# A change to a kernel

A Trainium2 kernel in raw Bass. Each change is traced through the code before it is run; then its result is given, and at the end why.

## The inputs

From the reference program:

~~~python
kernel_name = 'mk_flamingo_gated_d2_seqx_r2_f53e9f'
~~~

The reference program's inputs, by name, type and shape:

~~~text
x: float32 [8, 512, 512]
ctx_1024: float32 [8, 120, 512]
mask_BxS2_ik0: int32 [8, 120]
g_xattn: float32 [2]
g_ffn: float32 [2]
L0_xattn_W_q: float32 [512, 512]
L0_xattn_W_k: float32 [512, 512]
L0_xattn_W_v: float32 [512, 512]
L0_xattn_W_o: float32 [512, 512]
L0_ffn_Wc: float32 [512, 32, 4]
L0_ffn_bc: float32 [32, 4]
L0_ffn_W1: float32 [32, 4, 512, 32]
L0_ffn_b1: float32 [32, 4, 32]
L0_ffn_W2: float32 [32, 4, 512, 32]
L0_ffn_b2: float32 [32, 4, 512]
L1_xattn_Wq: float32 [512, 512]
L1_xattn_bq: float32 [512]
L1_xattn_Wk: float32 [512, 512]
L1_xattn_bk: float32 [512]
L1_xattn_Wv: float32 [512, 512]
L1_xattn_bv: float32 [512]
L1_xattn_Wo: float32 [512, 512]
L1_xattn_bo: float32 [512]
L1_ffn_W_r: float32 [512, 512]
L1_ffn_W_k: float32 [512, 512]
L1_ffn_W_v: float32 [512, 512]
L1_ffn_mu_r: float32 [512]
L1_ffn_mu_k: float32 [512]
~~~

## The kernel

This version passes the check below. Parts that the changes do not touch are left out, as marked.

~~~python
from collections import namedtuple
from contextlib import ExitStack
import concourse.bass as bass
import numpy as np
from concourse import mybir
ALU = mybir.AluOpType
ACT = mybir.ActivationFunctionType
AX = mybir.AxisListType
F32 = mybir.dt.float32
F32R = mybir.dt.float32r
I32 = mybir.dt.int32
P = 128
# ... lines 13 to 15 left out
C = D // P
# ... lines 17 to 30 left out
def f(ap):
    return ap.bitcast(F32)
# ... lines 33 to 48 left out
             ("a1_x", (X_SPAN, 8 * KB), "f_dif"), ("a1_x", (2 * X_SPAN, 8 * KB), "f_xmkh"),
             ("a1_xth", (-32, 16 * KB + 32), "f_xt f_xmkl"), ("a1_qh", (0, 8 * KB), "f_xmrh"),
             ("a1_ql", (0, 8 * KB), "f_xmrl"), ("a1_bc", (0, 16 * KB), "f_wh2 f_wl2"),
             ("a1_woh", (0, 16 * KB), "f_kh f_kl"), ("a1_ath", (0, 8 * KB), "f_th"), ("a1_atl", (0, 8 * KB), "f_ka f_kk"),
             ("a1_pvs", (0, 4 * KB), "f_tmp"), ("e_b1", (0, 400), "f_mu f_gate f_stats f_mv f_mark f_ve f_rstd")]
HALF = B // 2
Engines = namedtuple("Engines", "sync gpsimd scalar vector tensor")
LN_STEPS = 4
QUERIES_AFTER = {23: (0, 1), 24: (2,), 26: (3,)}
MAXIMA_AFTER = {n: ((n - 24) // 2, (0, 1) if n % 2 == 0 else (2, 3)) for n in range(24, 32)}
MERGE_AT, WEIGHT_AT, NORM_AT, QUERIES_AT, ROWS_AT = 41, 43, 45, (47, 49, 51, 53), 58
MAXIMA_AT = {49 + n: (n // 2, (0, 1) if n % 2 == 0 else (2, 3)) for n in range(8)}
Ahead = namedtuple("Ahead", "load_weights load_first load_keys load_second load_output_weight constants first_norm query_weights_high query_weights_low first_norm_high "
                            "first_norm_low begin_act begin_dve begin_pe")
Begun = namedtuple("Begun", "load_ahead gather emptied evict_act evict_dve on_act chosen")
Behind = namedtuple("Behind", "load act dve pe")
Front = namedtuple("Front", "cleared half_written written groups_read spare_banks banks")
Prepared = namedtuple("Prepared", "load_x load_weight load_constants high_parts low_parts tanh_gate power first_token "
                                  "mixes_low transposed mixes_high stats_first variance_first norm_first mixes_first transposes banks_back")
class Place:
    def __init__(self, nc, start, end):
        self.nc, self.here, self.end, self.at = nc, start, end, {}
    def __call__(self, name, shape, dt=F32):
        at = -(-self.here // 32) * 32
        self.here = at + 4 * int(np.prod(shape[1:]))
        assert self.here <= self.end, (name, self.here - self.end)
        self.at[name] = at
        return self.nc.alloc_sbuf_tensor_at(name, shape, dt, offset=at)
    def over(self, name, shape, other, dt=F32):
        return self.nc.alloc_sbuf_tensor_at(name, shape, dt, offset=self.at[other])
class Steps:
    def __init__(self, eng, sem, base=0):
        self.eng, self.sem, self.base, self.n = eng, sem, base, 0
    def count(self, ins):
        ins.then_inc(self.sem, 1)
        self.n += 1
    def link(self, ins):
        self.count(ins)
        self.eng.wait_ge(self.sem, self.base + self.n)
class Semaphores:
    def __init__(self, nc):
        self.nc, self.held = nc, []
    def __call__(self, name):
        self.held.append(self.nc.alloc_semaphore(name=name))
        return self.held[-1]
    def passed(self, first, last):
        old = self.held[first:last]
        numbers = [s.num for s in old]
        assert numbers == list(range(numbers[0], numbers[-1] + 1))
        del self.held[first:last]
        for s in old:
            self.nc.release_semaphore(s)
        return range(numbers[0], numbers[-1] + 1)
def three_passes(pe, out, lhs, rhs, ready=None, begun=False):
    for c in range(C):
        if ready is not None:
            ready(c)
        (ah, al), (bh, bl) = lhs(c), rhs(c)
        pe.matmul(out, ah, bh, start=(c == 0 and not begun), stop=False)
        pe.matmul(out, ah, bl, start=False, stop=False)
        last = pe.matmul(out, al, bh, start=False, stop=(c == C - 1))
    return last
def keys_and_values(nc, sb, sem, bank, ctx_t, weights, biases, mask, mask_t, x, kh_d, kl_d, v_d, norms_d, following):
    N = B * S2
    HALF = N // 2
    NB, NK, NV, NX = 4, 3, 4, 2
    NORMS = 3
    w_hl = [(sb(f"kv_wh{i}", [P, C, D], F32R), sb(f"kv_wl{i}", [P, C, D], F32R)) for i in range(3)]
    wh, wl = [a for a, _ in w_hl], [a for _, a in w_hl]
    raw = [sb.over(f"kv_raw{i}", [P, C, D], f"kv_wl{i}") for i in range(3)]
    ch, cl, craw = sb("kv_ch", [P, C, N], F32R), sb("kv_cl", [P, C, N], F32R), sb("kv_craw", [P, C, N])
    held, dropped = sb("kv_held", [P, N]), sb("kv_dropped", [P, N])
    fill = held
    kh, kl = sb("kv_kh", [P, NK, HALF], F32R), sb("kv_kl", [P, NK, HALF], F32R)
    vo = sb("kv_vo", [S2, NV, D + 1])
    bk, bv, bv_hl, low_row = sb("kv_bk", [P, C]), sb("kv_bv", [2, D]), sb("kv_bv_hl", [2, D], F32R), sb("kv_low_row", [2, 1])
    one, ones = sb("kv_one", [2, S2]), sb("kv_ones", [2, S2], F32R)
    mcol_i, vm = sb("kv_mcol_i", [S2, B], I32), sb("kv_vm", [S2, B])
    share, empty, mean = sb("kv_share", [P, B]), sb("kv_empty", [P, B]), sb("kv_mean", [P, C, B])
    stats, mv, mark = sb("kv_stats", [P, NT, 6]), sb("kv_mv", [P, NT, 2]), sb("kv_mark", [P, 1])
    ve, mhalf, norms = sb("kv_ve", [P, NT]), sb("kv_mhalf", [P, NT]), sb("kv_norms", [P, B, 2, NT])
    xb, mask_i = sb("kv_xb", [P, NX, NT, D]), sb("kv_mask_i", [P, N], I32)
    full = [sem(f"kv_full{i}") for i in range(NB)]
    ctx_in, bias_in = [sem(f"kv_ctx_in{c}") for c in range(C)], sem("kv_bias_in")
    w_in = [sem(f"kv_w_in{i}") for i in range(4)]
    hi_done, lo_done = sem("kv_hi_done"), sem("kv_lo_done")
    k_hi, k_lo, v_done = sem("kv_k_hi"), sem("kv_k_lo"), sem("kv_v_done")
    k_st, v_st = [sem(f"kv_k_st{i}") for i in range(NK)], [sem(f"kv_v_st{i}") for i in range(NV)]
    mask_in, held_done, vm_done, bv_done = sem("kv_mask_in"), sem("kv_held_done"), sem("kv_vm_done"), sem("kv_bv_done")
    filled, new_hi, new_lo = (sem("kv_" + s) for s in ("filled", "new_hi", "new_lo"))
    x_in, norm_st = [sem(f"kv_x_in{i}") for i in range(NX)], [sem(f"kv_norm_st{i}") for i in range(3)]
# ... lines 140 to 146 stand in the diff
    QUERY_WEIGHT, QUERY_WEIGHT_LOW, BIAS, NORMED_LATER = 18, 21, 8, 25
    def sync(sp):
        def load_w(i):
            sp.dma_start(raw[SLOT[i]][:, :, :], weights[i].rearrange("(c p) n -> p c n", p=P)).then_inc(w_in[i], 16)
        def load_x(j):
            sp.dma_start(xb[:, j % NX], x[j].rearrange("(t p) d -> p t d", p=P)).then_inc(x_in[j % NX], 16)
        def store_norm(j):
# ... lines 154 to 160 stand in the diff
            sp.dma_start(kl_d[lay][rows, cols], f(kl[:, n % NK, :])).then_inc(k_st[n % NK], 16)
        def store_v(lay, u):
            n = 8 * lay + u
# ... lines 164 to 171 stand in the diff
        sp.dma_start(mcol_i[:, :], mask_t).then_inc(mask_in, 16)
        load_x(1)
        sp.dma_start(bk[:, :], biases[0]).then_inc(bias_in, 16)
        sp.dma_start(bv[:, :], biases[1].partition_broadcast(2)).then_inc(bias_in, 16)
        load_w(3)
        for n, (lay, kind, u) in enumerate(units):
            if n == 8:
                for b in range(NB):
                    sp.wait_ge(full[b], 2)
                load_w(2)
            if kind == "v":
                store_v(lay, u)
            else:
                store_k(lay, u)
            if n and n % 4 == 0 and n // 4 <= NORMS:
                store_norm(n // 4 - 1)
            if n % 4 == 2 and n // 4 + NX < NORMS:
                sp.wait_ge(ve_done, n // 4 + 1)
                load_x(n // 4 + NX)
            if n == 9:
                sp.wait_ge(norm_st[0], 16)
                sp.wait_ge(held_done, 1)
                following.load_first(sp)
            if n == 12:
                following.load_weights(sp)
            if n == 17:
                for b in range(NK):
                    sp.wait_ge(k_st[b], 32 * len(range(b, 8, NK)))
                sp.wait_ge(v_st[0], 16)
                following.load_keys(sp)
            if n == 23:
                for stored in norm_st[1:3]:
                    sp.wait_ge(stored, 16)
                following.load_second(sp)
        sp.wait_ge(full[(len(units) - 1) % NB], len(units) // NB)
        following.load_output_weight(sp)
        for i in range(NK):
            sp.wait_ge(k_st[i], 32 * len(range(i, 16, NK)))
        for i in range(NV):
            sp.wait_ge(v_st[i], 16 * 16 // NV)
        sp.wait_ge(norm_st[2], 16 * (NORMS - 2))
    def gpsimd(pool):
        steps = Steps(pool, pchain)
        pool.memset(mhalf[:, :], -0.5)
        pool.memset(vo[:, :, D:D + 1], 1.0)
        pool.memset(one[:, :], 1.0)
        steps.link(pool.memset(low_row[:, :], 0.0))
        steps.link(pool.affine_select(out=low_row[:, :], in_=low_row[:, :], compare_op=ALU.not_equal, fill=-1.0, base=-1,
                                      pattern=[[0, 1]], channel_multiplier=1))
        pool.drain().then_inc(const, 1)
        for n in range(len(units)):
            following.constants(pool, n)
            if n == NORMED_LATER:
                following.first_norm(pool, 1, range(C))
            if n % 4 == 1 and n // 4 < NORMS:
                j = n // 4
                pool.wait_ge(ve_done, j + 1)
                pool.tensor_tensor(norms[:, j, 1, :], ve[:, :], mhalf[:, :], ALU.pow).then_inc(rstd_done, 1)
    def scalar(act):
        def high_parts(i):
            act.wait_ge(w_in[i], 16)
# ... lines 233 to 241 stand in the diff
                high_parts(SPLITS[n])
            if n == QUERY_WEIGHT:
                following.query_weights_high(act)
            if kind == "v" and lay:
                act.wait_ge(full[n % NB], n // NB + 1)
                act.wait_ge(vm_done, 1)
                act.wait_ge(v_st[k], 16 * ((8 + u) // NV))
                act.activation(vo[:, k, D:D + 1], vm[:, u:u + 1], ACT.Copy)
                act.activation(vo[:, k, 0:D], bank[n % NB][0:S2, :], ACT.Copy, scale=vm[:, u:u + 1]).then_inc(v_done, 1)
            else:
                act.wait_ge(full[n % NB], n // NB + 1)
                if kind == "v":
                    if u >= NV:
                        act.wait_ge(v_st[k], 16 * (u // NV))
                    act.wait_ge(const, 1)
                    act.activation(vo[:, k, 0:D], bank[n % NB][0:S2, :], ACT.Copy).then_inc(v_done, 1)
                else:
                    if lay or u >= NK:
                        act.wait_ge(k_st[k], 32 * ((8 * lay + u) // NK))
                    act.activation(kh[:, k, :], bank[n % NB][:, 0:HALF], ACT.Identity,
                                   bias=bk[:, u // 2:u // 2 + 1] if lay else 0.0).then_inc(k_hi, 1)
            if n in NORMED_HIGH:
                following.first_norm_high(act, 0, NORMED_HIGH[n])
            if n == RENEW:
                act.wait_ge(full[n % NB], n // NB + 1)
                for c in range(C):
                    act.wait_ge(filled, c + 1)
                    act.activation(ch[:, c], craw[:, c], ACT.Copy).then_inc(new_hi, 1)
            following.begin_act(act, n)
    def vector(dve):
        steps = Steps(dve, chain)
        def low_parts(hi, lo, whole, count):
            for c in range(C):
                dve.wait_ge(hi_done, count + c + 1)
                dve.tensor_tensor(lo[:, c], whole[:, c], f(hi[:, c]), ALU.subtract).then_inc(lo_done, 1)
        def mask_tables():
            dve.wait_ge(mask_in, 32)
            dve.tensor_scalar(dropped[:, :], mask_i[:, :], 0.0, None, ALU.is_equal)
            steps.link(dve.tensor_scalar(held[:, :], mask_i[:, :], 0.0, None, ALU.not_equal))
            steps.link(dve.tensor_reduce(share[:, :], held[:, :].rearrange("p (b s) -> p b s", s=S2), AX.X, ALU.add))
            dve.tensor_scalar(empty[:, :], share[:, :], 0.0, None, ALU.is_equal)
            steps.link(dve.tensor_scalar(share[:, :], share[:, :], 1.0, None, ALU.max))
            steps.link(dve.reciprocal(share[:, :], share[:, :]))
            dve.drain().then_inc(held_done, 1)
            steps.link(dve.tensor_scalar(vm[:, :], mcol_i[:, :], 0.0, None, ALU.not_equal))
            steps.link(dve.tensor_tensor(vm[:, :], vm[:, :], empty[0:S2, :], ALU.max))
            dve.drain().then_inc(vm_done, 1)
        def norm(j):
            dve.wait_ge(x_in[j % NX], 16 * (j // NX + 1))
            dve.wait_ge(const, 1)
            steps.count(dve.memset(mark[:, :], 0.0))
            for t in range(NT):
                ins = dve.bn_stats(stats[:, t, :], xb[:, j % NX, t, :])
            steps.link(ins)
            steps.count(dve.memset(mark[:, :], 0.0))
            for t in range(NT):
                ins = dve.bn_aggr(mv[:, t, :], stats[:, t, :])
            steps.link(ins)
            if j:
                dve.wait_ge(rstd_done, j)
# ... lines 302 to 308 stand in the diff
                i = SPLITS[n]
                low_parts(wh[SLOT[i]], wl[SLOT[i]], raw[SLOT[i]], C * TURN_OF[i])
            if n == MASKS:
                mask_tables()
            src = bank[n % NB]
            if kind == "k":
                dve.wait_ge(k_hi, 8 * lay + u + 1)
                if lay or u >= NK:
                    dve.wait_ge(k_st[k], 32 * ((8 * lay + u) // NK))
                if lay:
                    dve.scalar_tensor_tensor(out=kl[:, k, :], in0=src[:, 0:HALF], scalar=bk[:, u // 2:u // 2 + 1],
                                             in1=f(kh[:, k, :]), op0=ALU.add, op1=ALU.subtract).then_inc(k_lo, 1)
                else:
                    dve.tensor_tensor(kl[:, k, :], src[:, 0:HALF], f(kh[:, k, :]), ALU.subtract).then_inc(k_lo, 1)
            if n == BIAS:
                dve.wait_ge(bias_in, 32)
                dve.wait_ge(const, 1)
                dve.tensor_copy(ones[:, :], one[:, :])
                steps.link(dve.tensor_copy(bv_hl[:, :], bv[:, :]))
                dve.scalar_tensor_tensor(out=bv_hl[:, :], in0=f(bv_hl[:, :]), scalar=low_row[:, 0:1], in1=bv[:, :],
                                         op0=ALU.mult, op1=ALU.add).then_inc(bv_done, 1)
            if n in KEPT:
                for c in KEPT[n]:
                    ins = dve.tensor_tensor(craw[:, c], craw[:, c], held[:, :], ALU.mult)
                steps.link(ins)
            if n in MEANS:
                for c in MEANS[n]:
                    ins = dve.tensor_reduce(mean[:, c], craw[:, c].rearrange("p (b s) -> p b s", s=S2), AX.X, ALU.add)
                steps.link(ins)
                of = slice(MEANS[n][0], MEANS[n][-1] + 1)
                steps.link(dve.tensor_tensor(mean[:, of], mean[:, of],
                                             share[:, :].unsqueeze(1).broadcast_to([P, len(MEANS[n]), B]), ALU.mult))
            if n in FILLS:
                c = FILLS[n]
                by_batch = lambda a: a.rearrange("p (b s) -> p b s", s=S2)
                if c:
                    dve.wait_ge(filled, c)
                steps.link(dve.tensor_tensor(by_batch(fill[:, :]), by_batch(dropped[:, :]),
                                             mean[:, c].unsqueeze(2).broadcast_to([P, B, S2]), ALU.mult))
                dve.tensor_tensor(craw[:, c], craw[:, c], fill[:, :], ALU.add).then_inc(filled, 1)
            if n in NORMED:
                following.first_norm(dve, 0, NORMED[n])
            if n in NORMED_LOW:
                following.first_norm_low(dve, 0, NORMED_LOW[n])
            if n == QUERY_WEIGHT_LOW:
                following.query_weights_low(dve)
            if n % 4 == 1 and n // 4 < NORMS:
                norm(n // 4)
            if n == RENEW:
                for c in range(C):
                    dve.wait_ge(new_hi, c + 1)
                    dve.tensor_tensor(cl[:, c], craw[:, c], f(ch[:, c]), ALU.subtract).then_inc(new_lo, 1)
            following.begin_dve(dve, n)
    def tensor(pe):
# ... lines 363 to 376 stand in the diff
                elif lay and not u:
                    ready = lambda c: pe.wait_ge(new_lo, c + 1)
                last = three_passes(
                    pe, bank[n % NB][:, 0:HALF],
                    lambda c: (wh[s][:, c, m * P:(m + 1) * P], wl[s][:, c, m * P:(m + 1) * P]),
                    lambda c: (ch[:, c, cols], cl[:, c, cols]), ready)
            else:
                cols = slice(u * S2, (u + 1) * S2)
                if lay:
                    pe.wait_ge(bv_done, 1)
                    pe.matmul(bank[n % NB][0:S2, :], ones[:, :], bv_hl[:, :], start=True, stop=False)
                last = three_passes(pe, bank[n % NB][0:S2, :],
                                    lambda c: (ch[:, c, cols], cl[:, c, cols]),
                                    lambda c: (wh[s][:, c, :], wl[s][:, c, :]), begun=lay == 1)
            last.then_inc(full[n % NB], 1)
            following.begin_pe(pe, n)
    def banks_read(pe):
        pe.wait_ge(k_lo, 16)
    return Engines(sync, gpsimd, scalar, vector, tensor), banks_read
class Tiles:
    def __init__(self, nc, before, rooms):
        self.nc, self.rooms, self.places = nc, rooms, {}
        self.before = {name: at for place in before for name, at in place.at.items()}
    @property
    def at(self):
        return {name: at for place in self.places.values() for name, at in place.at.items()}
    def __call__(self, name, shape, dt=F32):
        for of, (skip, size), names in self.rooms:
            if name in names.split():
                if (of, skip) not in self.places:
                    start = self.before[of] + skip
                    self.places[of, skip] = Place(self.nc, start, start + size)
                return self.places[of, skip](name, shape, dt)
    def over(self, name, shape, other, dt=F32):
        return self.nc.alloc_sbuf_tensor_at(name, shape, dt, offset=self.at[other])
class Uses:
    def __init__(self, before, turn, last, after=(), first=None):
        self.before, self.turn, self.last, self.after = before, turn, last, after
        self.first = turn if first is None else first
    def n(self, i, kind, k):
        known = i is None or isinstance(i, int)
        names = {None: self.before, 0: self.first, B - 1: self.last, B: self.after}.get(i, self.turn) \
            if known else self.turn
        at = [x for x, name in enumerate(names) if name == kind][k]
        if i is None:
            return at
        at += len(self.before)
        if known and i == 0:
            return at
        if known and i == B:
            return at + len(self.first) + len(self.turn) * (B - 2) + len(self.last)
        return i * len(self.turn) + (at + len(self.first) - len(self.turn))
def attention(nc, lay, io, early, late, sem, eight, after, front=None, turned_place=None):
    route, merge = lay == 0, lay == 1
    if route:
        S = Uses(["score"], ["score"] * 3 + ["bc"] + ["max"] * C + ["score"], ["score"] * 3 + ["bc"])
        V = Uses(["q"] * 2, ["pv"] * C + ["q"] * 2 + ["o"] * 2, ["pv"] * C + ["o"] * 2)
        W = Uses(["q"] * 2, ["ln2"] * 2 + ["q"] * 2 + ["o"] * 2, ["ln2"] * 2 + ["o"] * 2, ["ln2"] * 2,
                 ["q"] * 2 + ["o"] * 2)
        TB = Uses(["max"] * 8 + ["mt"], ["ln2"] * 2 + ["logits", "chosen", "mt"], ["ln2"] * 2 + ["logits", "chosen"],
                  ["ln2"] * 2 + ["logits", "chosen"], ["mt"])
    else:
        S = Uses(["score"], ["score"] * 3 + ["ln1", "bc"] + ["max"] * C + ["score"],
                 ["score"] * 3 + ["bc"])
        V = Uses(["ln1"] + ["q"] * 2, ["pv"] * C + ["q"] * 2 + ["o"] * 2, ["pv"] * C + ["o"] * 2)
        W = Uses(["merge"] * 2 + ["ln1"] + ["q"] * 2, ["merge"] * 2 + ["q"] * 2 + ["o"] * 2, ["o"] * 2)
        TB = Uses(["merge"] * 2 + ["ln1"] + ["max"] * 8 + ["mt"], ["merge"] * 2 + ["mt"], [])
    M = Uses(([] if route else ["ln1"]) + ["max"] * 8, ["sum"], ["sum"])
    XS = 3 if merge else 5
    TQ = T // 4
    WV = (("w", W), ("v", V))
    TW = (("t", TB), ("w", W))
    MT = (("m", M), ("t", TB))
    FOUR = (*TW, ("v", V), ("m", M))
    n_ = lambda s: f"a{lay}_{s}"
    shapes = dict(
        wqh=([P, C, D], F32R), wql=([P, C, D], F32R), woh=([P, C, D], F32R), wol=([P, C, D], F32R),
        kl=([P, C, S2], F32R), mpick=([P, C, S2], F32R), kbd=([P, C, HJ * S2], F32R), vals=([S2, D + 1], F32),
        pick=([S2, H, DK], F32), bc=([P, C, P], F32R), mx=([P, NT, HJ, DK], F32), ident=([P, P], F32),
        mhalf=([P, NT], F32), gate=([P, 2], F32), part=([P, 1], F32), stats=([P, NT, 6], F32), mv=([P, NT, 2], F32),
# ... lines 457 to 502 left out
    w_in = [sem(n_(f"w_in{i}")) for i in range(3)]
# ... lines 504 to 537 left out
    def load_x(sp, j, sem_=x_in):
# ... lines 539 to 542 left out
    def load_keys(sp, j):
        cols = bass.ds(j * S2, S2)
        src = io["kh"].rearrange("(c j p) s -> j p c s", p=DK, j=HJ)
        for a in range(HJ):
            sp.dma_start(f(kbd[a * DK:(a + 1) * DK, :, a * S2:(a + 1) * S2]), src[a][:, :, cols])\
              .then_inc(kbd_in, 16)
        sp.dma_start(f(kl[:, :, :]), rows(io["kl"])[:, :, cols]).then_inc(k_in, 16)
    def load_v(sp, j):
        sp.dma_start(v[:, :], io["v"][bass.ds(j * S2, S2), :]).then_inc(v_in, 16)
    def load_experts(sp, j, t):
        of = 0 if isinstance(j, int) and j < HALF else 1
        src = io["rp"][of].rearrange("u (c j a t) s d -> (u c) s j t a d", c=2, a=GT, t=NT)
        for a in range(GT):
            sp.dma_start(rp[:, t, a:a + 1], src[:, :, bass.ds(j - HALF * of, 1), t, a]).then_inc(rp_in[t], 16)
    def load_perm(sp, j):
        sp.dma_start(f(permb[:, :]), io["perm"][:, bass.ds(j * T, T)]).then_inc(permb_in, 16)
    def load_query_weight(sp):
        sp.dma_start(raw_q[:, :, :], rows(io["wq"])).then_inc(w_in[0], 16)
    def load_output_weight(sp):
        sp.dma_start(raw_o[:, :, :], rows(io["wo"])).then_inc(w_in[1], 16)
# ... lines 563 to 565 left out
    def load_weights(sp):
        load_query_weight(sp)
        sp.dma_start(raw_c[:, :, :], rows(io["wc"])).then_inc(w_in[2], 16)
# ... lines 569 to 635 left out
    def query_weights_high(act):
        act.wait_ge(w_in[0], 16)
        for c in range(C):
            act.activation(wqh[:, c], raw_q[:, c], ACT.Copy).then_inc(w_hi[0], 1)
        if route:
            act.wait_ge(w_in[2], 16)
            act.activation(wch[:, :, :], raw_c[:, :, :], ACT.Copy).then_inc(e_hi, 1)
    def query_weights_low(dve):
        low_parts(dve, 0)
        dve.wait_ge(e_hi, 1)
        dve.tensor_tensor(wcl[:, :, :], raw_c[:, :, :], f(wch[:, :, :]), ALU.subtract).then_inc(e_lo, 1)
    def output_weights_high(act):
        act.wait_ge(w_in[1], 16)
        for c in range(C):
            act.activation(woh[:, c], raw_o[:, c], ACT.Copy).then_inc(w_hi[1], 1)
    def low_parts(eng, i):
        hi, lo, raw = ((wqh, wql, raw_q), (woh, wol, raw_o))[i]
        for c in range(C):
            eng.wait_ge(w_hi[i], c + 1)
            eng.tensor_tensor(lo[:, c], raw[:, c], f(hi[:, c]), ALU.subtract).then_inc(w_lo[i], 1)
    def first_norm(pool, j, cs):
# ... lines 657 to 659 left out
        for c in cs:
            pool.wait_ge(xr_in, 32 * (j + 1))
            pool.tensor_tensor(of(c), of(c), mean, ALU.subtract).then_inc(centred, 1)
# ... lines 663 to 665 left out
    def first_norm_high(act, j, cs=range(C)):
        for c in cs:
            act.wait_ge(scaled, C * j + c + 1)
            act.activation(xth[:, c], xr[:, c], ACT.Copy).then_inc(xt_hi, 1)
    def first_norm_low(dve, j, cs=range(C)):
        for c in cs:
            dve.wait_ge(xt_hi, C * j + c + 1)
            dve.tensor_tensor(xtl[:, c], xr[:, c], f(xth[:, c]), ALU.subtract).then_inc(xt_lo, 1)
# ... lines 674 to 682 left out
    def load_behind(sp, u):
# ... lines 684 to 686 left out
        if u == 7:
            load_perm(sp, 0)
            sp.dma_start(b2[:, :], io["b2"]).then_inc(w_in[2], 16)
# ... lines 690 to 816 left out
    def gpsimd(pool):
        if merge:
            constants(pool, 0)
        else:
            low_parts(pool, 1)
# ... lines 822 to 847 left out
        def turn(i):
# ... lines 849 to 866 left out
            if merge and first_turn(i):
                low_parts(pool, 1)
            for q in range(C):
                pool.wait_ge(a_hi, C * i + q + 1)
                pool.tensor_tensor(quarter(atl, q), quarter(pvs, q), f(quarter(ath, q)), ALU.subtract).then_inc(a_lo, 1)
# ... lines 872 to 877 left out
            if merge and last:
                after[0].low_parts(pool, 0)
# ... lines 880 to 886 left out
    def scalar(act, step_of=None):
        def turned_high(i, cs):
            for c in cs:
                k, use = turned(i, c)
                act.wait_ge(full[k], use + 1)
                act.activation(xth[:, c], bank[k][:, :], ACT.Copy).then_inc(xt_hi, 1)
        def second_norm(i, cs):
            for c in cs:
                k, uses = TW[c % 2]
                act.wait_ge(full[k], uses.n(i, "ln2", c // 2) + 1)
                act.activation(ath[:, c], bank[k][:, :], ACT.Copy).then_inc(yt_hi, 1)
# ... lines 898 to 903 left out
        def negated_max(i):
            act.wait_ge(full["t"], TB.n(i, "mt", 0) + 1)
            act.activation(mt[:, :], bank["t"][:, :], ACT.Copy, scale=-1.0).then_inc(free["t"], 1)
        def choices_out(i):
# ... lines 908 to 911 left out
            act.activation(after[0].chosen[:, (i - 1) * NT:i * NT] if at_once else chosen[:, :, :],
                           bank["t"][:, :].rearrange("p (t e) -> p t e", t=NT), ACT.Copy).then_inc(free["t"], 1)
# ... lines 914 to 925 left out
        def turn(i):
# ... lines 927 to 934 left out
            def values(g):
                act.wait_ge(full["v"], V.n(i, "pv", g) + 1)
                act.activation(pvs[:, g], bank["v"][:, :], ACT.Copy).then_inc(free["v"], 1)
# ... lines 938 to 974 left out
            for q in range(C):
                act.wait_ge(free[f"s{q}"], S.n(i, "bc", 0) + 1)
                act.activation(quarter(ath, q), quarter(pvs, q), ACT.Copy).then_inc(a_hi, 1)
# ... lines 978 to 997 left out
        def behind(act, p):
            if p == 20:
                act.wait_ge(front.cleared, 1)
            if p == 22:
                act.wait_ge(w_in[2], 16)
                act.activation(b2h[:, :], b2[:, :], ACT.Copy).then_inc(e_hi, 1)
# ... lines 1004 to 1024 left out
    def vector(dve, step_of=None):
# ... lines 1026 to 1060 left out
        def apply(x, count, to=xn):
# ... lines 1062 to 1064 left out
            for t in range(NT):
                dve.tensor_scalar(to[:, t, :], x[:, t, :], mv[:, t, 0:1], rstd[:, t:t + 1],
                                  ALU.subtract, ALU.mult).then_inc(normed, 1)
# ... lines 1068 to 1077 left out
        def turned_low(i, j, cs):
            for c in cs:
                k, _ = turned(i, c)
                dve.wait_ge(xt_hi, C * j + c + 1)
                dve.tensor_tensor(xtl[:, c], bank[k][:, :], f(xth[:, c]), ALU.subtract)\
                   .then_inc(free[k], 1)
        def second_norm(i, cs):
            for c in cs:
                k = TW[c % 2][0]
                dve.wait_ge(yt_hi, C * (i - 1) + c + 1)
                dve.tensor_tensor(atl[:, c], bank[k][:, :], f(ath[:, c]), ALU.subtract).then_inc(free[k], 1)
        def queries(j, ms):
            for m in ms:
# ... lines 1091 to 1093 left out
                if merge:
                    ins = dve.scalar_tensor_tensor(out=dst, in0=src, scalar=bq[:, m:m + 1], in1=f(qh[:, m]),
                                                   op0=ALU.add, op1=ALU.subtract)
                else:
                    ins = dve.tensor_tensor(dst, src, f(qh[:, m]), ALU.subtract)
# ... lines 1099 to 1120 left out
        def behind(dve, p):
            if p == 20:
                dve.wait_ge(front.cleared, 1)
            if p == 26:
# ... lines 1125 to 1130 left out
                dve.tensor_tensor(b2l[:, :], b2[:, :], f(b2h[:, :]), ALU.subtract).then_inc(e_lo, 1)
                dve.wait_ge(gated, 1)
            if p == MERGE_AT:
# ... lines 1134 to 1138 left out
                low_parts(dve, 0)
# ... lines 1140 to 1167 left out
        def turn(i):
# ... lines 1169 to 1224 left out
            for t in range(NT):
# ... lines 1226 to 1245 left out
                if merge and last:
                    after[0].mixes_first(dve, 1, (t,))
                    after[0].low_parts(dve, 1, (t,))
# ... lines 1249 to 1258 left out
    def tensor(pe, banks_read=None, step_of=None):
# ... lines 1260 to 1288 left out
        def queries(i, m):
            k, uses = WV[m % 2]
            pe.wait_ge(free[k], uses.n(i, "q", m // 2))
            cols = slice(m * P, (m + 1) * P)
            three_passes(pe, bank[k][:, :], lambda c: (wqh[:, c, cols], wql[:, c, cols]),
# ... lines 1294 to 1311 left out
        def scores(i, j, g):
# ... lines 1313 to 1319 left out
            for n, rhs in enumerate((qh[:, g], ql[:, g], qh[:, g], mt[:, :])):
                if g == 0 and n == 3:
                    pe.wait_ge(free["t"], TB.n(i, "mt", 0) + 1)
                for b in range(HJ):
                    at = slice(b * DK, (b + 1) * DK)
# ... lines 1325 to 1328 left out
        def merge_tile(i, j, t):
# ... lines 1330 to 1333 left out
            out, cols = bank[k], slice(t * P, (t + 1) * P)
# ... lines 1335 to 1337 left out
            else:
                pe.matmul(out[:, :], permb[:, cols], b2h[:, :], start=True, stop=False, skip_group_check=True)
                pe.matmul(out[:, :], permb[:, cols], b2l[:, :], start=False, stop=False, skip_group_check=True)
# ... lines 1341 to 1401 left out
        def turn(i):
# ... lines 1403 to 1425 left out
            def spread():
# ... lines 1427 to 1429 left out
                for g in range(C):
                    for q in range(C):
                        at = slice(q * DK, (q + 1) * DK)
# ... lines 1433 to 1492 left out
            for t in range(NT):
# ... lines 1494 to 1505 left out
                out, cols = bank[k][:, :], slice(t * P, (t + 1) * P)
                pe.wait_ge(a_lo, C * i + t + 1)
                for m in range(C):
                    pe.matmul(out, ath[:, m, cols], woh[:, m, :], start=(m == 0), stop=False)
                    pe.matmul(out, ath[:, m, cols], wol[:, m, :], start=False, stop=False)
                    ins = pe.matmul(out, atl[:, m, cols], woh[:, m, :], start=False, stop=(m == C - 1))
# ... lines 1512 to 1542 left out
def experts(nc, sb, sem, eight, io, behind):
# ... lines 1544 to 1595 left out
    def load_choices(sp, q):
        tiles = slice(q * XQ, (q + 1) * XQ)
# ... lines 1598 to 1605 left out
    def load_ahead(sp, part):
# ... lines 1607 to 1613 left out
        elif part == 1:
            tiles = slice(NTILE - 2 * NT, NTILE - NT)
# ... lines 1616 to 1649 left out
    def gathered(c, s, a):
        b, _ = use(SETS * c + s, a)
        ts = slice(TS * a, TS * (a + 1))
# ... lines 1653 to 1657 left out
    def evict_act(act, c, s, banks):
        block_read(act, c, s)
        for a in banks:
# ... lines 1661 to 1663 left out
            act.activation(dst, src, ACT.Copy).then_inc(g_free[b], 1)
# ... lines 1665 to 1671 left out
    def scalar(act):
        def results(p):
# ... lines 1674 to 1676 left out
            for q in range(2):
                if result_on_act(p, q):
                    b, n = result_bank(p, q)
                    act.wait_ge(g_full[b], n + 1)
                    act.activation(slot(u)[:, 2 * (p % 2) + q], gbank[b][:, :], ACT.Copy).then_inc(g_free[b], 1)
# ... lines 1682 to 1730 left out
    def gather(pe, c, s, tokens=None):
# ... lines 1732 to 1738 left out
        for t in range(TS):
            for a in range(4):
                rows = slice(a * G, (a + 1) * G)
# ... lines 1742 to 1747 left out
    def tensor(pe):
# ... lines 1749 to 1763 left out
        def results(p):
# ... lines 1765 to 1772 left out
            for a in range(EJ):
                rows, (q, c) = slice(a * EF, (a + 1) * EF), divmod(a, 2)
# ... lines 1775 to 1814 left out
def feed_forward(nc, tile, sem, eight, ident, mhalf, io):
# ... lines 1816 to 1840 left out
    w_in, c_in, x_in, x_st = [sem(f"f_w_in{i}") for i in range(3)], sem("f_c_in"), sem("f_x_in"), sem("f_x_st")
# ... lines 1842 to 1850 left out
    def load_weight(sp, i):
        sp.dma_start(raws[i][:, :, :], io["w"][i].rearrange("(c p) n -> p c n", p=P)).then_inc(w_in[i], 16)
# ... lines 1853 to 1856 left out
    def high_parts(act, i):
        act.wait_ge(w_in[i], 16)
        for c in range(C):
            act.activation(wh[i][:, c], raws[i][:, c], ACT.Copy).then_inc(w_hi[i], 1)
    def low_parts(eng, i, chunks=range(C)):
        for c in chunks:
            eng.wait_ge(w_hi[i], c + 1)
            eng.tensor_tensor(wl[i][:, c], raws[i][:, c], f(wh[i][:, c]), ALU.subtract).then_inc(w_lo[i], 1)
# ... lines 1865 to 1876 left out
    def mixes_low(pool, j, a):
        for c in range(C):
            pool.wait_ge(mix_hi[a], C * j + c + 1)
            pool.tensor_tensor(xm[a][1][:, c], mix[:, a, c % 2], f(xm[a][0][:, c]), ALU.subtract)\
                .then_inc(mix_lo[a], 1)
    def transposed(act, i, chunks=range(C)):
        for c in chunks:
            k, use = turned(i, c)
            act.wait_ge(full[k], use + 1)
            act.activation(xt[:, c, 1:T + 1], bank[k][:, :], ACT.Copy).then_inc(free[k], 1)
    def mixes_high(act, j, a, chunks=range(C)):
        for c in chunks:
            act.wait_ge(mixed[a], C * j + c + 1)
            act.activation(xm[a][0][:, c], mix[:, a, c % 2], ACT.Copy).then_inc(mix_hi[a], 1)
# ... lines 1891 to 1901 left out
    def normalise(dve, x, j):
        dve.wait_ge(rstd_done, j + 1)
        for t in range(NT):
            dve.tensor_scalar(xn[:, t, :], x[:, t, :], mv[:, t, 0:1], rstd[:, t:t + 1], ALU.subtract, ALU.mult)\
               .then_inc(xn_done, 1)
    def mixes(dve, steps, i, j, a, chunks=range(C)):
        for c in chunks:
            if a == 0:
                k, use = turned(i, c)
                dve.wait_ge(free[k], use + 1)
                steps.link(dve.tensor_tensor(dif[:, c], xt[:, c, 1:T + 1], xt[:, c, 0:T], ALU.subtract))
# ... lines 1913 to 2001 left out
    def vector(dve):
# ... lines 2003 to 2006 left out
        def turn(i):
# ... lines 2008 to 2013 left out
            for m in range(C):
                dve.wait_ge(k_hi, C * i + m + 1)
                dve.wait_ge(squared, C * i + m + 1)
                dve.tensor_tensor(kl[:, m], kk[:, m % 2], f(kh[:, m]), ALU.subtract).then_inc(k_lo, 1)
            if not last_turn(i):
                mixes(dve, steps, i, i + 1, 0)
                if isinstance(i, int) and i == 0:
                    low_parts(dve, 2)
# ... lines 2022 to 2040 left out
    def tensor(pe, banks_read):
        pe.wait_ge(w_lo[0], C)
        def turn(i):
            pe.wait_ge(mix_lo[0], C * (i + 1))
            for m in range(C):
                cols = slice(m * P, (m + 1) * P)
                pe.wait_ge(free[f"f_k{m % 2}"], 2 * i + m // 2)
                three_passes(pe, bank[f"f_k{m % 2}"][:, :], lambda c: (wh[0][:, c, cols], wl[0][:, c, cols]),
# ... lines 2049 to 2054 left out
            for t in range(NT):
                cols = slice(t * P, (t + 1) * P)
                pe.wait_ge(free[f"f_r{t % 2}"], 2 * i + t // 2)
                three_passes(pe, bank[f"f_r{t % 2}"][:, :], lambda c: (xm[1][0][:, c, cols], xm[1][1][:, c, cols]),
# ... lines 2059 to 2061 left out
            for t in range(NT):
                cols = slice(t * P, (t + 1) * P)
                pe.wait_ge(free[f"f_v{t % 2}"], out_use(i, t))
                three_passes(pe, bank[f"f_v{t % 2}"][:, :], lambda c: (kh[:, c, cols], kl[:, c, cols]),
# ... lines 2066 to 2069 left out
    return Engines(sync, gpsimd, scalar, vector, tensor), \
        Prepared(load_x, load_weight, load_constants, high_parts, low_parts, tanh_gate, power, first_token, mixes_low,
                 transposed, mixes_high, stats_first, variance_first, norm_first, mixes_first, transposes, banks_back)
def build(nc, a, out):
    def dram(name, shape, dt=F32):
        return nc.dram_tensor(name, shape, dt).ap()
    N = B * S2
# ... lines 2077 to 2091 left out
    with ExitStack() as ctx:
        eight = [ctx.enter_context(nc.psum_tensor(f"b{i}", [P, 512], F32)) for i in range(8)]
        sem = Semaphores(nc)
# ... lines 2095 to 2104 left out
        kv, banks_read = keys_and_values(nc, Place(nc, split, top), sem, eight, a["ctx_t"],
# ... lines 2106 to 2152 left out
def kernel(**inputs):
# ... lines 2154 to 2159 left out
    arrays = dict(
        x=g["x"], x_t=g["x"].transpose(0, 2, 1), ctx_t=g["ctx_1024"].reshape(B * S2, D).T, mask=g["mask_BxS2_ik0"], mask_t=g["mask_BxS2_ik0"].T,
# ... lines 2162 to 2182 left out
~~~

## The check

Each version is built for the chip and then run in the instruction-level simulator with its race detector on. The run must end, and the outputs must be finite and agree with the reference within bounds. A version can fail by a data race, a semaphore race, a deadlock, NaN or inf, wrong values, a read of memory that it has not written, or a refusal by the build. The simulator fills memory that was never written with NaN and refuses most reads of bytes that still belong to an earlier tile.

## Change 1, to the kernel above

~~~diff
--- before.py
+++ after.py
@@ -140,7 +140,9 @@
     const, ve_done, rstd_done = (sem("kv_" + s) for s in ("const", "ve_done", "rstd_done"))
     chain, pchain = sem("kv_chain"), sem("kv_pchain")
     units = [(lay, kind, u) for lay, kind in ((0, "k"), (0, "v"), (1, "v"), (1, "k")) for u in range(8)]
-    SLOT, TURN_OF = (2, 1, 2, 0), (0, 2, 4, 3)
+    SLOT, TURN_OF = (2, 1, 2, 0), (0, 3, 5, 4)
+    tile_of = lambda lay, u: (u // 2, u % 2) if lay else (u % C, u // C)
+    of_half = lambda h: slice(h * HALF, (h + 1) * HALF)
     SPLITS, MASKS = {3: 1, 10: 3, 20: 2}, 6
     KEPT, MEANS, FILLS, RENEW = {7: (0, 1), 8: (2, 3)}, {9: (0, 1), 11: (2, 3)}, {12: 0, 13: 1, 14: 2, 15: 3}, 23
     NORMED, NORMED_HIGH, NORMED_LOW = {16: (0, 1), 18: (2, 3)}, {18: (0, 1), 19: (2, 3)}, {19: (0, 1), 20: (2, 3)}
@@ -154,7 +156,7 @@
             sp.wait_ge(rstd_done, j + 1)
             sp.dma_start(norms_d[j], norms[:, j]).then_inc(norm_st[min(j, 2)], 16)
         def store_k(lay, u):
-            n, m, half = 8 * lay + u, u // 2, u % 2
+            n, (m, half) = 8 * lay + u, tile_of(lay, u)
             rows, cols = slice(m * P, (m + 1) * P), slice(half * HALF, (half + 1) * HALF)
             sp.wait_ge(k_lo, n + 1)
             sp.dma_start(kh_d[lay][rows, cols], f(kh[:, n % NK, :])).then_inc(k_st[n % NK], 16)
@@ -164,8 +166,12 @@
             sp.wait_ge(v_done, n + 1)
             sp.dma_start(v_d[lay][u * S2:(u + 1) * S2, :], vo[:, n % NV, :]).then_inc(v_st[n % NV], 16)
         load_w(0)
-        for c in range(C):
-            sp.dma_start(craw[:, c], ctx_t.rearrange("(c p) n -> p c n", p=P)[:, c]).then_inc(ctx_in[c], 16)
+        for h in range(2):
+            if h:
+                sp.wait_ge(w_in[0], 16)
+            for c in range(C):
+                sp.dma_start(craw[:, c, of_half(h)], ctx_t.rearrange("(c p) n -> p c n", p=P)[:, c, of_half(h)])\
+                  .then_inc(ctx_in[c], 16)
         load_w(1)
         load_x(0)
         sp.dma_start(mask_i[:, :], mask.rearrange("b s -> (b s)").partition_broadcast(P)).then_inc(mask_in, 16)
@@ -233,9 +239,10 @@
             for c in range(C):
                 act.activation(wh[SLOT[i]][:, c], raw[SLOT[i]][:, c], ACT.Copy).then_inc(hi_done, 1)
         high_parts(0)
-        for c in range(C):
-            act.wait_ge(ctx_in[c], 16)
-            act.activation(ch[:, c], craw[:, c], ACT.Copy).then_inc(hi_done, 1)
+        for h in range(2):
+            for c in range(C):
+                act.wait_ge(ctx_in[c], 16 * (h + 1))
+                act.activation(ch[:, c, of_half(h)], craw[:, c, of_half(h)], ACT.Copy).then_inc(hi_done, 1)
         for n, (lay, kind, u) in enumerate(units):
             k = (8 * lay + u) % (NK if kind == "k" else NV)
             if n in SPLITS:
@@ -302,7 +309,11 @@
             dve.tensor_scalar(norms[:, j, 0, :], mv[:, :, 0], 1.0, None, ALU.mult)
             dve.tensor_scalar(ve[:, :], mv[:, :, 1], EPS, None, ALU.add).then_inc(ve_done, 1)
         low_parts(wh[SLOT[0]], wl[SLOT[0]], raw[SLOT[0]], 0)
-        low_parts(ch, cl, craw, C)
+        for h in range(2):
+            for c in range(C):
+                dve.wait_ge(hi_done, C * (h + 1) + c + 1)
+                dve.tensor_tensor(cl[:, c, of_half(h)], craw[:, c, of_half(h)], f(ch[:, c, of_half(h)]), ALU.subtract)\
+                   .then_inc(lo_done, 1)
         for n, (lay, kind, u) in enumerate(units):
             k = (8 * lay + u) % (NK if kind == "k" else NV)
             if n in SPLITS:
@@ -363,14 +374,14 @@
         for n, (lay, kind, u) in enumerate(units):
             i = 2 * lay + (kind == "v")
             if n:
-                pe.wait_ge(lo_done, C * (TURN_OF[i] + 1 if i else 2))
+                pe.wait_ge(lo_done, C * (TURN_OF[i] + 1 if i else 2 + tile_of(lay, u)[1]))
             if n >= NB:
                 was, of, k = units[n - NB]
                 pe.wait_ge(v_done if of == "v" else k_lo, 8 * was + k + 1)
             s = SLOT[i]
             if kind == "k":
-                m, half = u // 2, u % 2
-                cols = slice(half * HALF, (half + 1) * HALF)
+                m, half = tile_of(lay, u)
+                cols = of_half(half)
                 ready = None
                 if not n:
                     ready = lambda c: pe.wait_ge(lo_done, C + c + 1)
~~~

### Trace

1. The diff, in order.
 - `TURN_OF` becomes (0, 3, 5, 4). `tile_of` and `of_half` are new.
 - `store_k` takes its `kh_d`/`kl_d` block from `tile_of`.
 - The `craw` load becomes eight DMAs, two on each `ctx_in[c]`, with a wait on `w_in[0]` between the halves.
 - ScalarE writes `ch` by half, waiting `ctx_in[c]` at 16 and then 32, with eight `hi_done` increments.
 - VectorE writes `cl` by half, with eight `lo_done` increments.
 - TensorE takes new `lo_done` thresholds and the new tile order.

2. Counts of `hi_done` and `lo_done`. Weight 0 gives 4 to each, half 0 brings 8, and half 1 brings 12. At n=3, weight 1 calls `low_parts(..., C * TURN_OF[i])` with 12, so it waits for `hi_done` 13 to 16. At n=10, weight 3 has turn 4 and base 16. At n=20, weight 2 has turn 5 and base 20. `SPLITS` is {3: 1, 10: 3, 20: 2}, so both engines reach totals 16, 20 and 24 in that order. The constants agree.

3. TensorE thresholds. At n=0, `ready` waits `C + c + 1`, which is 5 to 8. Those are half 0's chunks of `cl`, and `tile_of(0, 0)` is (0, 0). At n=1 to 3 the half is 0 and the wait is 4*2=8. At n=4 to 7 the half is 1 and the wait is 4*3=12. At n=8 (i=1) the wait is 4*4=16, at n=16 (i=3) it is 4*5=20, and at n=24 (i=2) it is 4*6=24. Each value follows the last write of the operand it guards. The matmul also reads `ch`, and VectorE's `lo_done` increment follows its wait on the matching `hi_done`, so that read is covered as well.

4. Does the new tile order mix up stores or biases? In layer 0, u=5 gives m=1, half=1. TensorE uses weight columns 128:256 and context columns HALF:N, and `store_k` writes rows 128:256 and the same second-half columns. Over u=0..7 every (m, half) pair appears once. Layer 0 has no bias. Layer 1 keeps (u//2, u%2), which matches `bk[:, u // 2:u // 2 + 1]`. Slots of `kh`/`kl` and banks still go by n and u. No wrong value arises here.

5. Can VectorE alter `craw` too early? `KEPT[7]` multiplies `craw` in place. Before the unit loop VectorE has waited for `hi_done` 12, so ScalarE's reads of both halves are complete. VectorE's own subtractions come earlier and are counted, but do they finish reading before the in-place write? At unit 6 `mask_tables` makes VectorE wait on its own `chain` through `steps.link`, and that wait covers its earlier subtractions. `RENEW` rewrites full chunks after `filled`. `full[23 % 4] >= 6` covers the last matmul read of the old `ch`. This place closes.

6. Deadlock. SP waits `w_in[0] >= 16` after issuing `load_w(0)`, and that load depends on nothing later. ScalarE's waits on `ctx_in[c]` at 32 need only SP's second group. VectorE needs ScalarE, and TensorE needs VectorE. No cycle forms. If a split waits for `w_in[1]`, SP issues `load_w(1)` without needing any compute.

7. Now the shared semaphore. SP issues, for h=0, chunk 0's half with `.then_inc(ctx_in[c], 16)`, then chunks 1 to 3. It then runs `sp.wait_ge(w_in[0], 16)` and issues chunk 0's second half on the same `ctx_in[0]`. ScalarE runs `act.wait_ge(ctx_in[c], 16 * (h + 1))`. For h=0, c=0 that is 16, followed by a read of `craw[:, 0, 0:HALF]`. Question: is the first half complete whenever `ctx_in[0]` is 16?

8. The candidate that could order them is the wait on `w_in[0]`. That semaphore counts the weight DMA, issued before all the context DMAs. Its reaching 16 says the weight has landed, and says nothing of the context DMAs issued after it. No `ctx_in` wait stands on SP, and none on `hi_done`. So when SP passes, `ctx_in[0]` may still be anywhere below 16, and the second DMA can start.

9. Does the queue order close it? Both halves leave from SP and have 128 partitions, so each spreads over 16 engines. The Trainium skill's page on DMA bandwidth and descriptors states that two DMAs in flight sharing one semaphore let the later one's early engine completions fill the count, and asks for one semaphore per in-flight slot. With engine 15 late, the first half gives 15, the second half's engine 0 gives one more, and the count is 16 while engine 15's partitions of half 0 are unwritten. ScalarE then reads those partitions, and VectorE reads the same region after `hi_done`. The suspicion stands: the threshold of 16 can be met by increments of either transfer.

10. Do comparable printed waits have the same shape? `bias_in` and `mask_in` take two DMAs each, but are waited at the full 32. `k_st` takes two per slot and is waited in multiples of 32. The next pair on that slot is issued only after `k_lo`, which lies behind the earlier wait. `x_in[j % NX]` is reused after `ve_done`. The old `ctx_in[c]` had one DMA and a wait for 16. The partial wait on a semaphore with two unordered DMAs is new. The second threshold, 32, needs both transfers in full and is sound.

11. Operands. The half slices of `craw`, `ch` and `cl` stay in SBUF with unchanged dtypes, partitions from dim 0 and contiguous columns. No allocation changes. The build has nothing to refuse here.

12. Weighing. Counts, tile mapping, stores and dependencies close. What remains is `ctx_in[c] >= 16` while the second half's DMA may already be incrementing the same semaphore, with no wait on SP for the first. That is primarily an ambiguous wait, a semaphore race, and the possible early read of `craw` follows from it. A detector that treated one queue's DMAs as completing in order would let it through, which leaves some doubt. The forecast is a semaphore race at the first context waits.

Verdict before the run: it fails with a semaphore race (chance of passing: 20 in 100).

### Result

The version failed with a semaphore race.

~~~text
SemaphoreRace: Activation (I-2174) waits for semaphore $206 kv_ctx_in0 >= 16, which can be met by SP (I-225) (incremented it to 16) and also by SP (I-230) (incremented it to 32): on hardware the wait may pass after either.
~~~

## Trying a fix

Steps 7 to 9 found this fault. The Activation wait `kv_ctx_in0 >= 16` counts the first-half DMA (I-225, to 16), but the second-half DMA (I-230, to 32) is held only by `w_in[0]`, so either can supply counts; `ctx_in[1]` to `ctx_in[3]` share the pattern.

~~~diff
--- before.py
+++ after.py
@@ -171,4 +171,6 @@
                 sp.wait_ge(w_in[0], 16)
             for c in range(C):
+                if h:
+                    sp.wait_ge(ctx_in[c], 16)
                 sp.dma_start(craw[:, c, of_half(h)], ctx_t.rearrange("(c p) n -> p c n", p=P)[:, c, of_half(h)])\
                   .then_inc(ctx_in[c], 16)
~~~

SP now issues each second half only after that chunk's first half has supplied all 16. The uncounted increments are thus ordered after the counted ones, for all four chunks. The new waits need only DMAs already issued by SP, so they add no cycle, and 32 still means both halves. No semaphore or space is added. What remains is a second fault in the new order or counts, which steps 2 to 5 found sound. Chance of passing: 90 in 100.

The patched version passed the check.

The pass confirms that the semaphore race is gone in the simulator; the patched version was not run on a chip. The patch cures the fault, but with more order than the data need: the halves of a chunk fill disjoint columns of `craw`, and now cannot be in flight together. SP also issues `load_w(1)` and the DMAs behind it only after all four first halves have landed. No other printed place needs mending.

## Why change 1 failed

The deciding rule comes from the message and from the Trainium skill's DMA page: while two DMAs in flight raise one semaphore, a count below their total does not show that the first has landed. By that page the wait could pass early on a chip too, and ScalarE could then read bytes that have not landed; this was not run.

Before the change each context semaphore had one DMA and a wait for its full 16, so nothing else could supply the count.

The trace in hindsight. The forecast was right. Step 9 decided it, after step 8 asked whether `w_in[0]` could order the halves and found that it could not.

The result settles step 12's doubt: the detector does not treat the increments of these two DMAs of one queue on their shared semaphore as ordered. The patched version keeps the tile order, `TURN_OF` and the `w_in[0]` wait and passes, which agrees with steps 2 to 6 for the simulator.

To carry over. When one DMA is split into several that keep its semaphore, check that each wait below the full total has the later DMA held back until the earlier one has completed, or give each DMA its own semaphore. A wait on a transfer that was issued before the earlier DMA, as `w_in[0]`'s was here, does not hold the later one back.
